# A change to a kernel

A Trainium2 kernel in Tile for eight cores. Each change is traced through the code before it is run; then its result is given, and at the end why.

## The inputs

From the reference program:

~~~python
kernel_name = 'mk_prb_d2_jaxref_r8_00fd4c'
~~~

The reference program's inputs, by name, type and shape, before any split over the cores:

~~~text
L0_attn_query: bfloat16 [2, 512, 256]
L0_attn_w_q: bfloat16 [256, 2048]
L0_attn_b_q: bfloat16 [2048]
L0_attn_w_k: bfloat16 [256, 2048]
L0_attn_b_k: bfloat16 [2048]
L0_attn_w_v: bfloat16 [256, 2048]
L0_attn_b_v: bfloat16 [2048]
L0_attn_w_o: bfloat16 [2048, 256]
L0_attn_b_o: bfloat16 [256]
L0_ffn_sim_matrix: bfloat16 [256, 32]
L0_ffn_gates: bfloat16 [32]
L0_ffn_w_q: bfloat16 [32, 64, 256]
L0_ffn_w_k: bfloat16 [32, 64, 256]
L0_ffn_w_v: bfloat16 [32, 64, 256]
L0_ffn_o_weights: bfloat16 [32, 64, 256]
L1_attn_Wq: bfloat16 [256, 256]
L1_attn_bq: bfloat16 [256]
L1_attn_Wk: bfloat16 [256, 256]
L1_attn_bk: bfloat16 [256]
L1_attn_Wv: bfloat16 [256, 256]
L1_attn_bv: bfloat16 [256]
L1_attn_Wo: bfloat16 [256, 256]
L1_attn_bo: bfloat16 [256]
L1_ffn_gate_weight: bfloat16 [8, 256]
L1_ffn_gate_up_proj: bfloat16 [8, 1024, 256]
L1_ffn_down_proj: bfloat16 [8, 256, 512]
~~~

## The kernel

This version passes the check below.

~~~python
import math
from contextlib import ExitStack, nullcontext
import ml_dtypes
import numpy as np
import concourse.bass as bass
import concourse.tile as tile
from concourse import mybir
from concourse.libnrt import (
    PhysicalAddress,
    get_dma_mask_from_physical,
    logical_to_physical_core_id,
)
BF = mybir.dt.bfloat16
F32 = mybir.dt.float32
U32 = mybir.dt.uint32
POOL = mybir.EngineType.Pool
ALU = mybir.AluOpType
ACTF = mybir.ActivationFunctionType
AX = mybir.AxisListType
NEG = -1e30
C8 = ("core_a", "core_b", "hbm")
C4 = ("core_b", "hbm")
def input_shard_spec():
    return {
        "L0_attn_query": ("core_a", None, None),
        "L0_attn_w_q": (None, C4),
        "L0_attn_b_q": (C4,),
        "L0_attn_w_k": (None, C4),
        "L0_attn_b_k": (C4,),
        "L0_attn_w_v": (None, C4),
        "L0_attn_b_v": (C4,),
        "L0_attn_w_o": (C4, None),
        "L1_ffn_gate_up_proj": (C8, None, None),
        "L1_ffn_down_proj": (C8, None, None),
    }
def _peers(arm):
    base = arm.logical - arm.logical % 8
    res = []
    for r in range(8):
        ph = logical_to_physical_core_id(base + r, arm.node_id_4)
        res.append((PhysicalAddress.from_phys(ph), get_dma_mask_from_physical(arm.pa.phys, ph)))
    return res
def _pick(masks, per):
    taken = 0
    res = [0] * len(masks)
    for k in sorted(range(len(masks)), key=lambda i: bin(masks[i]).count("1")):
        free = [e for e in range(16) if (masks[k] >> e) & 1 and not (taken >> e) & 1][:per]
        assert len(free) == per, (masks, per)
        res[k] = sum(1 << e for e in free)
        taken |= res[k]
    return res
def _consts():
    p = np.arange(128)
    ident = np.eye(128, dtype=np.float32)
    maskd = np.where(p[None, :] > p[:, None], NEG, 0.0).astype(np.float32)
    id2 = (p[:, None] % 64 == np.arange(64)[None, :]).astype(np.float32)
    id32 = (p[:, None] % 32 == np.arange(32)[None, :]).astype(np.float32)
    hm = (p[:, None] // 32 == (np.arange(64) // 16)[None, :]).astype(np.float32)
    blk4 = 0.25 * (p[:, None] // 16 == np.arange(4)[None, :]).astype(np.float32)
    cb = np.concatenate([ident, maskd, id2, id32, hm, blk4], axis=1).astype(ml_dtypes.bfloat16)
    inde = (p[:, None] // 4 == np.arange(32)[None, :]).astype(np.float32)
    tri = (np.arange(32)[None, :] < p[:, None] // 4).astype(np.float32)
    rm = (p[:, None] % 4 == np.arange(4)[None, :]).astype(np.float32)
    iota8 = np.tile(np.arange(8, dtype=np.float32)[None, :], (128, 1))
    par = 0.5 * np.stack([p < 64, p >= 64], axis=1).astype(np.float32)
    id33 = (p[:, None] == np.arange(33)[None, :]).astype(np.float32)
    cf = np.concatenate([inde, tri, rm, iota8, par, id33], axis=1).astype(np.float32)
    c = np.arange(224)
    maske = np.where(c[None, :] - 96 > (p % 32)[:, None], NEG, 0.0).astype(ml_dtypes.bfloat16)
    start = 2 ** (-2 ** (-(math.log2(16) - 3)))
    sl = np.array([start * start**i for i in range(16)], dtype=np.float32)
    parts = []
    rem = sl.astype(np.float64)
    for _ in range(3):
        s = rem.astype(np.float32).astype(ml_dtypes.bfloat16).astype(np.float64)
        parts.append(s)
        rem = rem - s
    qrow = np.zeros((6, 4, 4, 4, 32))
    for k in range(3):
        for g in range(4):
            for h in range(4):
                qrow[k, g, :, h, :] = parts[k][4 * g + h]
                qrow[3 + k, g, :, h, :] = parts[k][4 * g + h]
    krow = np.zeros((6, 2, 4, 2, 4, 32))
    for r in range(4):
        for n in range(4):
            pos = 128 * n + 32 * r + np.arange(32) - 511
            a = -256.0 * ((-pos) // 256)
            krow[0:3, n // 2, :, n % 2, r, :] = a
            krow[3:6, n // 2, :, n % 2, r, :] = pos - a
    qk = np.stack([qrow.reshape(6, 2048), krow.reshape(6, 2048)], axis=1).astype(ml_dtypes.bfloat16)
    return cb, cf, maske, qk
def kernel(tc, ins, outs):
    nc = tc.nc
    PE, ACT, DVE, GP, SP = nc.tensor, nc.scalar, nc.vector, nc.gpsimd, nc.sync
    ET = mybir.EngineType
    I = ins
    x = I["L0_attn_query"]
    out = outs[0]
    cb_np, cf_np, me_np, qk_np = _consts()
    cb_d = nc.inline_tensor(cb_np, name="cbd")
    cf_d = nc.inline_tensor(cf_np, name="cfd")
    me_d = nc.inline_tensor(me_np, name="med")
    qk_d = nc.inline_tensor(qk_np, name="qkd")
    XNS = 2200
    SC0 = 1.0 / math.sqrt(128.0)
    with (
        tc.sbuf_pool(name="sb", bufs=1) as sb,
        tc.sbuf_pool(name="wk", bufs=3) as wk,
        tc.psum_pool(name="psA", bufs=2) as psA,
        tc.psum_pool(name="psB", bufs=2) as psB,
        tc.psum_pool(name="psC", bufs=4) as psC,
        tc.manual_schedule(engines={ET.SP}),
    ):
        def T(shape, dt, name):
            return sb.tile(shape, dt, name=name)
        def two(shape, dt, name):
            return [T(shape, dt, name + "ab"[k]) for k in range(2)]
        recv1 = two([128, 2, 256], BF, "recv1")
        XT = two([128, 2, 2, 8, 32], BF, "XT")
        recvK = two([70, 4, 256], BF, "recvK")
        recvV = two([128, 2, 4, 65], BF, "recvV")
        recv3 = two([128, 4, 256], BF, "recv3")
        recv4 = two([64, 8, 256], BF, "recv4")
        xt = T([128, 4, 256], BF, "xt")
        xr = x[0].rearrange("(n p) c -> p n c", p=128)
        SP.dma_start(out=xt[:, 0:2, :], in_=xr[:, 0:2, :])
        ACT.dma_start(out=xt[:, 2:4, :], in_=xr[:, 2:4, :])
        cb = T([128, 420], BF, "cb")
        ACT.dma_start(out=cb[:], in_=cb_d[:, :])
        cf = T([128, 111], F32, "cf")
        brow = T([8, 128], BF, "brow")
        wsb = {}
        for nm in ("q", "k", "v"):
            wsb[nm] = T([128, 2, 512], BF, "w" + nm)
        SP.dma_start(out=wsb["q"][:], in_=I["L0_attn_w_q"].rearrange("(a p) f -> p a f", p=128))
        ACT.dma_start(out=wsb["k"][:], in_=I["L0_attn_w_k"].rearrange("(a p) f -> p a f", p=128))
        SP.dma_start(out=brow[0:4, :], in_=I["L0_attn_b_q"].rearrange("(h d) -> h d", d=128))
        SP.dma_start(out=brow[4:8, :], in_=I["L0_attn_b_v"].rearrange("(h d) -> h d", d=128))
        SP.dma_start(out=wsb["v"][:], in_=I["L0_attn_w_v"].rearrange("(a p) f -> p a f", p=128))
        simb = T([128, 2, 32], BF, "simb")
        SP.dma_start(out=simb[:], in_=I["L0_ffn_sim_matrix"].rearrange("(a p) e -> p a e", p=128))
        SP.dma_start(out=cf[:], in_=cf_d[:, :])
        gatb = T([128, 32], BF, "gatb")
        SP.dma_start(out=gatb[:], in_=I["L0_ffn_gates"].rearrange("(o e) -> o e", o=1).to_broadcast([128, 32]))
        for k in range(2):
            SP.dma_start(out=recvK[k][64:70].rearrange("p a b -> p (a b)"), in_=qk_d[:, 1, 1024 * k:1024 * k + 1024])
        brow1 = T([8, 64], BF, "brow1")
        for k, nm in enumerate(("bq", "bv")):
            SP.dma_start(out=brow1[4 * k:4 * k + 4, :], in_=I["L1_attn_" + nm].rearrange("(h d) -> h d", d=64))
        gw = T([8, 256], BF, "gw")
        SP.dma_start(out=gw[:], in_=I["L1_ffn_gate_weight"][:, :])
        bo = T([1, 2, 256], BF, "bo")
        SP.dma_start(out=bo[:, 0, :], in_=I["L0_attn_b_o"].rearrange("(o c) -> o c", o=1))
        SP.dma_start(out=bo[:, 1, :], in_=I["L1_attn_bo"].rearrange("(o c) -> o c", o=1))
        guT = T([128, 2, 1024], BF, "guT")
        dpT = T([128, 4, 256], BF, "dpT")
        for a in range(2):
            SP.dma_start_transpose(out=guT[:, a, :], in_=I["L1_ffn_gate_up_proj"][0][:, a * 128:(a + 1) * 128])
        for t in range(4):
            SP.dma_start_transpose(out=dpT[:, t, :], in_=I["L1_ffn_down_proj"][0][:, t * 128:(t + 1) * 128])
        wo = T([128, 4, 256], BF, "wo")
        SP.dma_start(out=wo[:], in_=I["L0_attn_w_o"].rearrange("(h p) f -> p h f", p=128))
        fv = T([128, 16, 256], BF, "fv")
        SP.dma_start(out=fv[:], in_=I["L0_ffn_w_v"].rearrange("e (s h) c -> (e s) h c", s=4))
        fo = T([128, 16, 256], BF, "fo")
        SP.dma_start(out=fo[:], in_=I["L0_ffn_o_weights"].rearrange("e (s h) c -> (e s) h c", s=4))
        jsp = SP.partition_id() % 4
        xo = two([64, 256], BF, "xo")
        xv = x[0].rearrange("(n j i) c -> n j i c", n=4, j=4)
        for n in range(4):
            SP.dma_start(out=xo[n // 2][32 * (n % 2):32 * (n % 2) + 32, :], in_=xv[n, bass.ds(jsp, 1)].rearrange("o i c -> (o i) c"))
        w1q = T([128, 2, 320], BF, "w1q")
        w1k = T([128, 2, 256], BF, "w1k")
        w1v = T([128, 2, 256], BF, "w1v")
        wo1 = T([64, 4, 256], BF, "wo1")
        for t, nm in ((w1k, "Wk"), (w1v, "Wv"), (w1q, "Wq")):
            SP.dma_start(out=t[:, :, 0:256], in_=I["L1_attn_" + nm].rearrange("(a p) f -> p a f", p=128))
        SP.dma_start(out=wo1[:], in_=I["L1_attn_Wo"].rearrange("(g p) f -> p g f", p=64))
        Qz = two([70, 4, 256], BF, "Qz")
        qkv = qk_d[:, 0, :].rearrange("p (g n c) -> p g n c", g=4, n=4)
        for k in range(2):
            SP.dma_start(out=Qz[k][64:70].rearrange("p g (n c) -> p g n c", n=2), in_=qkv[:, :, 2 * k:2 * k + 2, :])
        mask1 = T([128, 128], BF, "mask1")
        SP.dma_start(out=mask1[:], in_=me_d[:, bass.ds(96 - 32 * jsp, 128)])
        jdv = DVE.partition_id() % 4
        ident = cb[:, 0:128]
        maskd = cb[:, 128:256]
        id2 = cb[:, 256:320]
        id32 = cb[:, 320:352]
        hmk = cb[:, 352:416]
        blk4 = cb[0:64, 416:420]
        inde = cf[:, 0:32]
        tri = cf[:, 32:64]
        rm = cf[:, 64:68]
        iota8 = cf[:, 68:76]
        par = cf[:, 76:78]
        id33 = cf[0:33, 78:111]
        GP.memset(recv4[0][:], 0)
        warm = T([1, 1], F32, "warm")
        DVE.memset(warm[:], 0.0)
        ACT.activation(out=warm[:], in_=warm[:], func=ACTF.Exp)
        mh = T([128, 2], F32, "mh")
        GP.memset(mh[:], -0.5)
        mo = T([128, 1], F32, "mo")
        GP.memset(mo[:], -1.0)
        onesb = T([128, 128], BF, "onesb")
        DVE.memset(onesb[:], 1.0)
        onesf = T([128, 128], F32, "onesf")
        DVE.memset(onesf[:], 1.0)
        GP.memset(w1q[:, :, 256:320], 0)
        mv0 = T([128, 4, 2], F32, "mv0")
        rs0 = T([128, 4], F32, "rs0")
        xnb = T([128, 4, 256], BF, "xnb")
        xnT = T([128, 2, 512], BF, "xnT")
        def ln0_stats(hf):
            for t in (2 * hf, 2 * hf + 1):
                st = wk.tile([128, 6], F32, name="bnst")
                DVE.bn_stats(out=st[:], in_=xt[:, t, :])
                DVE.bn_aggr(out=mv0[:, t, :], in_=st[:])
            ve = T([128, 2], F32, "ve0%d" % hf)
            DVE.tensor_scalar(out=ve[:], in0=mv0[:, 2 * hf:2 * hf + 2, 1], scalar1=1e-5, scalar2=None, op0=ALU.add)
            pw = GP.tensor_tensor(out=rs0[:, 2 * hf:2 * hf + 2], in0=ve[:], in1=mh[:], op=ALU.pow)
            if hf == 1:
                with tc.issue_after(pw.ins):
                    GP.memset(recv4[1][:], 0)
        def ln0_norm(hf):
            for t in (2 * hf, 2 * hf + 1):
                DVE.tensor_scalar(out=xnb[:, t, :], in0=xt[:, t, :], scalar1=mv0[:, t, 0:1], scalar2=rs0[:, t:t + 1], op0=ALU.subtract, op1=ALU.mult)
        def ln0_T(hf):
            pt = psB.tile([128, 2, 256], BF, name="tpb", tag="b")
            for a in range(2):
                for t in range(2):
                    PE.transpose(pt[:, a, t * 128:(t + 1) * 128], xnb[:, 2 * hf + t, a * 128:(a + 1) * 128], ident)
            DVE.tensor_copy(out=xnT[:, :, 256 * hf:256 * hf + 256], in_=pt[:])
        bT = T([128, 8], F32, "bT")
        bqs = T([128, 4], F32, "bqs")
        def bias0():
            pb = psC.tile([128, 8], BF, name="pbias", tag="c")
            PE.transpose(pb[:], brow[:], ident[0:8, 0:8])
            DVE.tensor_copy(out=bT[:], in_=pb[:])
            DVE.tensor_scalar(out=bqs[:], in0=bT[:, 0:4], scalar1=SC0, scalar2=None, op0=ALU.mult)
        qT = T([128, 4, 512], BF, "qT")
        kT = T([128, 4, 512], BF, "kT")
        vv = T([128, 4, 4, 129], BF, "vv")
        GP.memset(vv[:, :, :, 128:129], 1.0)
        def qk_proj(h, hf):
            c0 = 256 * hf
            pq = psC.tile([128, 512], F32, name="pq", tag="c")
            for k, nm in enumerate("qk"):
                for a in range(2):
                    PE.matmul(pq[:, 256 * k:256 * k + 256], lhsT=wsb[nm][:, a, h * 128:(h + 1) * 128], rhs=xnT[:, a, c0:c0 + 256], start=a == 0, stop=a == 1)
            yield
            ACT.activation(out=qT[:, h, c0:c0 + 256], in_=pq[:, 0:256], func=ACTF.Identity, bias=bqs[:, h:h + 1], scale=SC0)
            (DVE.tensor_copy if h % 2 else ACT.copy)(out=kT[:, h, c0:c0 + 256], in_=pq[:, 256:512])
            yield
        def v_proj(t):
            pv = psC.tile([128, 512], F32, name="pv", tag="c")
            for a in range(2):
                PE.matmul(pv[:], lhsT=xnT[:, a, t * 128:(t + 1) * 128], rhs=wsb["v"][:, a, :], start=a == 0, stop=a == 1)
            yield
            dst, src = vv[:, t, :, 0:128], pv[:].rearrange("p (h d) -> p h d", h=4)
            ACT.copy(out=dst, in_=src)
            yield
        OT = two([128, 4, 256], BF, "OT")
        class Unit:
            def mx(self):
                self.nm = wk.tile([128, 1], F32, name="nm", bufs=6)
                DVE.tensor_reduce(out=self.nm[:], in_=self.S[:, 0:self.N], axis=AX.X, op=ALU.max, negate=True)
            def e(self):
                N = self.N
                self.P = wk.tile([128, 512], BF, name="P", bufs=5)
                ACT.activation(out=self.P[:, 0:N], in_=self.S[:, 0:N], func=ACTF.Exp, bias=self.nm[:])
            def t1(self):
                N, pp, eng = self.N, self.pp, self.ev
                self.PT = wk.tile([128, 512], BF, name="PT", bufs=4)
                if eng:
                    ACT.copy(out=self.PT[:, 0:N], in_=pp[:, 0:N])
                else:
                    DVE.tensor_copy(out=self.PT[:, 0:N], in_=pp[:, 0:N])
        pos = {}
        sref = {}
        class U0(Unit):
            ev = 0
            def __init__(self, h, n):
                self.h, self.n, self.N = h, n, 128 * (n + 1)
            def s(self):
                h, n, N = self.h, self.n, self.N
                self.S = psA.tile([128, 512], F32, name="S", tag="a")
                sref[h, n] = PE.matmul(self.S[:, 0:N], lhsT=qT[:, h, n * 128:(n + 1) * 128], rhs=kT[:, h, 0:N], start=True, stop=True)
                PE.matmul(self.S[:, N - 128:N], lhsT=ident, rhs=maskd, start=False, stop=True, skip_group_check=True)
            def t0(self):
                pp = psB.tile([128, 512], BF, name="pp", tag="b")
                for kb in range(self.n + 1):
                    PE.transpose(pp[:, kb * 128:(kb + 1) * 128], self.P[:, kb * 128:(kb + 1) * 128], ident)
                self.pp = pp
            def p(self):
                h, n = self.h, self.n
                n2 = n % 2
                if n2 == 0:
                    pos[0] = psC.tile([128, 2, 129], F32, name="po", tag="c")
                po = pos[0]
                for kb in range(n + 1):
                    PE.matmul(po[:, n2, :], lhsT=self.PT[:, kb * 128:(kb + 1) * 128], rhs=vv[:, kb, h, :], start=kb == 0, stop=kb == n)
                if n2:
                    rr = wk.tile([128, 2], F32, name="rr")
                    DVE.reciprocal(out=rr[:], in_=po[:, :, 128])
                    self.O = wk.tile([128, 2, 128], BF, name="On", bufs=3)
                    for k in range(2):
                        ACT.activation(out=self.O[:, k, :], in_=po[:, k, 0:128], func=ACTF.Copy, scale=rr[:, k:k + 1])
            def q(self):
                h, n = self.h, self.n
                if n % 2:
                    pt = psB.tile([128, 2, 128], BF, name="pot", tag="b")
                    for k in range(2):
                        PE.transpose(pt[:, k, :], self.O[:, k, :], ident)
                    dst = OT[n // 2][:, h, :].rearrange("p (j n i) -> p n j i", n=2, j=4)
                    src = pt[:].rearrange("p n (j i) -> p n j i", j=4)
                    if h % 2:
                        ACT.activation(out=dst, in_=src, func=ACTF.Identity, bias=bT[:, 4 + h:5 + h])
                    else:
                        DVE.tensor_scalar(out=dst, in0=src, scalar1=bT[:, 4 + h:5 + h], scalar2=None, op0=ALU.add)
        wvd = T([128, 2, 64], BF, "wvd")
        wodT = T([128, 2, 64], BF, "wodT")
        wod = T([64, 256], BF, "wod")
        cT = T([64, 128], BF, "cT")
        pool_op = [None]
        def gating():
            yield
            rsp = T([128, 4, 2], BF, "rsp")
            GP.tensor_copy(out=rsp[:, :, 0], in_=rs0[:])
            GP.tensor_tensor(out=rsp[:, :, 1], in0=rs0[:], in1=rsp[:, :, 0], op=ALU.subtract)
            mr = T([128, 4], F32, "mr")
            GP.tensor_tensor(out=mr[:], in0=rs0[:], in1=mv0[:, :, 0], op=ALU.mult)
            mrp = T([128, 4, 2], BF, "mrp")
            GP.tensor_copy(out=mrp[:, :, 0], in_=mr[:])
            GP.tensor_tensor(out=mrp[:, :, 1], in0=mr[:], in1=mrp[:, :, 0], op=ALU.subtract)
            sm = T([128, 2, 33], F32, "sm")
            simf = T([128, 2, 32], F32, "simf")
            GP.tensor_copy(out=simf[:], in_=simb[:])
            GP.tensor_tensor(out=sm[:, :, 0:32], in0=simb[:], in1=simb[:], op=ALU.mult)
            yield
            ps = psC.tile([128, 3, 2], F32, name="psr", tag="c")
            for a in range(2):
                for t in range(4):
                    PE.matmul(ps[:, a, :], lhsT=xt[:, t, a * 128:(a + 1) * 128], rhs=rsp[:, t, :], start=t == 0, stop=t == 3)
            for t in range(4):
                PE.matmul(ps[:, 2, :], lhsT=onesb[:], rhs=mrp[:, t, :], start=t == 0, stop=t == 3)
            yield
            s3 = T([128, 3], F32, "s3")
            DVE.tensor_reduce(out=s3[:], in_=ps[:], axis=AX.X, op=ALU.add)
            sr = T([128, 2], F32, "sr")
            GP.tensor_scalar(out=sr[:], in0=s3[:, 0:2], scalar1=s3[:, 2:3], scalar2=None, op0=ALU.subtract)
            GP.tensor_tensor(out=sm[:, :, 32], in0=sr[:], in1=sr[:], op=ALU.mult)
            srb = T([128, 2, 128], F32, "srb")
            for a in range(2):
                DVE.tensor_scalar(out=srb[:, a, :], in0=onesf[:], scalar1=sr[:, a:a + 1], scalar2=None, op0=ALU.mult)
            yield
            pn = psC.tile([128, 72], F32, name="pn", tag="c")
            for a in range(2):
                PE.matmul(pn[0:33, 64:65], lhsT=sm[:, a, :], rhs=onesf[:, 0:1], start=a == 0, stop=a == 1)
            for a in range(2):
                PE.matmul(pn[:, 0:32], lhsT=srb[:, a, :], rhs=simf[:, a, :], start=a == 0, stop=a == 1)
            yield
            nrm = T([33, 1], F32, "nrm")
            DVE.tensor_copy(out=nrm[:], in_=pn[0:33, 64:65])
            lg = T([128, 32], F32, "lg")
            DVE.tensor_copy(out=lg[:], in_=pn[:, 0:32])
            rn = T([33, 1], F32, "rn")
            GP.tensor_tensor(out=rn[:], in0=nrm[:], in1=mh[0:33, 0:1], op=ALU.pow)
            yield
            th = T([128, 32], F32, "th")
            yield
            ACT.activation(out=th[:], in_=gatb[:], func=ACTF.Tanh, scale=0.5)
            dg = T([33, 33], F32, "dg")
            GP.tensor_scalar(out=dg[:], in0=id33, scalar1=rn[:], scalar2=None, op0=ALU.mult)
            yield
            pr = psC.tile([128, 33], F32, name="prn", tag="c")
            PE.matmul(pr[:], lhsT=onesf[0:33, :], rhs=dg[:], start=True, stop=True)
            yield
            GP.tensor_scalar(out=th[:], in0=th[:], scalar1=0.5, scalar2=0.5, op0=ALU.mult, op1=ALU.add)
            rnb = T([128, 33], F32, "rnb")
            DVE.tensor_copy(out=rnb[:], in_=pr[:])
            tt = lambda o, i0, i1, op: GP.tensor_tensor(out=o, in0=i0, in1=i1, op=op)
            col = lambda nm: T([128, 1], F32, nm)
            GP.tensor_scalar(out=lg[:], in0=lg[:], scalar1=rnb[:, 32:33], scalar2=None, op0=ALU.mult)
            tt(lg[:], lg[:], rnb[:, 0:32], ALU.mult)
            tt(lg[:], lg[:], th[:], ALU.subtract)
            gr = T([128, 32], F32, "gr")
            GP.tensor_scalar(out=gr[:], in0=lg[:], scalar1=0.0, scalar2=None, op0=ALU.max)
            tmp = T([128, 32], F32, "gtmp")
            tt(tmp[:], lg[:], inde, ALU.mult)
            mk = T([128, 32], F32, "mk")
            GP.tensor_scalar(out=mk[:], in0=lg[:], scalar1=0.0, scalar2=None, op0=ALU.is_gt)
            yield
            yield
            nM, lc, ina, gc, ec = col("nM"), col("lc"), col("ina"), col("gc"), col("ec")
            DVE.tensor_reduce(out=nM[:], in_=gr[:], axis=AX.X, op=ALU.max, negate=True)
            DVE.tensor_reduce(out=lc[:], in_=tmp[:], axis=AX.X, op=ALU.add)
            yield
            GP.tensor_scalar(out=gc[:], in0=lc[:], scalar1=0.0, scalar2=None, op0=ALU.max)
            GP.tensor_scalar(out=ina[:], in0=nM[:], scalar1=0.0, scalar2=None, op0=ALU.is_ge)
            cg = T([128, 32], F32, "cg")
            GP.tensor_scalar(out=cg[:], in0=lg[:], scalar1=lc[:], scalar2=None, op0=ALU.is_gt)
            ce = T([128, 32], F32, "ce")
            GP.tensor_scalar(out=ce[:], in0=lg[:], scalar1=lc[:], scalar2=None, op0=ALU.is_equal)
            tt(ce[:], ce[:], tri, ALU.mult)
            tt(cg[:], cg[:], ce[:], ALU.add)
            er = T([128, 32], F32, "er")
            ACT.activation(out=er[:], in_=gr[:], func=ACTF.Exp, bias=nM[:])
            yield
            yield
            ACT.activation(out=ec[:], in_=gc[:], func=ACTF.Exp, bias=nM[:])
            tt(er[:], er[:], mk[:], ALU.mult)
            yield
            rank, dn, fb, mc = col("rank"), col("dn"), col("fb"), col("mc")
            DVE.tensor_reduce(out=rank[:], in_=cg[:], axis=AX.X, op=ALU.add)
            DVE.tensor_reduce(out=dn[:], in_=er[:], axis=AX.X, op=ALU.add)
            yield
            GP.tensor_scalar(out=dn[:], in0=ina[:], scalar1=16.0, scalar2=dn[:], op0=ALU.mult, op1=ALU.add)
            GP.tensor_scalar(out=fb[:], in0=rank[:], scalar1=16.0, scalar2=ina[:], op0=ALU.is_lt, op1=ALU.mult)
            GP.tensor_scalar(out=mc[:], in0=lc[:], scalar1=0.0, scalar2=fb[:], op0=ALU.is_gt, op1=ALU.max)
            yield
            DVE.reciprocal(out=dn[:], in_=dn[:])
            GP.tensor_scalar(out=ec[:], in0=ec[:], scalar1=mc[:], scalar2=dn[:], op0=ALU.mult, op1=ALU.mult)
            R = T([128, 4], BF, "R")
            pool_op[0] = GP.tensor_scalar(out=R[:], in0=rm, scalar1=ec[:], scalar2=None, op0=ALU.mult)
            yield
            xoT = T([128, 2, 4, 32], BF, "xoT")
            while (0, 2) not in sref:
                yield
            for k, (src, dst) in enumerate(((fv, wvd), (fo, wodT))):
                pw = psC.tile([128, 2, 16, 4], F32, name="pw", tag="c")
                for a in range(2):
                    for h in range(16):
                      with (tc.issue_after(sref[(0, 2)].ins) if k == a == h == 0 else nullcontext()):
                        PE.matmul(pw[:, a, h, :], lhsT=src[:, h, a * 128:(a + 1) * 128], rhs=R[:], start=True, stop=True)
                    yield
                    if a == 0:
                        DVE.tensor_copy(
                            out=xoT[:, k, :, :],
                            in_=xnT[:, k, :].rearrange("p (n j i) -> p n j i", n=4, j=4)[:, :, bass.ds(jdv, 1), :].rearrange("p n o i -> p n (o i)"),
                        )
                        yield
                DVE.tensor_copy(out=dst[:].rearrange("p a f -> p (a f)"), in_=pw[:].rearrange("p a h s -> p (a h s)"))
                yield
            pz = psC.tile([64, 256], BF, name="pz", tag="c")
            for a in range(2):
                PE.transpose(pz[:, a * 128:(a + 1) * 128], wodT[:, a, :], ident)
            yield
            DVE.tensor_copy(out=wod[:], in_=pz[:])
            yield
            pc = psC.tile([64, 128], F32, name="pc", tag="c")
            for a in range(2):
                PE.matmul(pc[:], lhsT=wvd[:, a, :], rhs=xoT[:, a, :, :].rearrange("p n i -> p (n i)"), start=a == 0, stop=a == 1)
            yield
            DVE.tensor_copy(out=cT[:], in_=pc[:])
            yield
        gwT = T([128, 2, 8], BF, "gwT")
        bT1 = T([64, 8], F32, "bT1")
        def ffn_prep():
            pgw = psC.tile([128, 32], BF, name="pgw", tag="c")
            for a in range(2):
                PE.transpose(pgw[:, 8 * a:8 * a + 8], gw[:, a * 128:(a + 1) * 128], ident[0:8, 0:8])
            PE.transpose(pgw[0:64, 16:24], brow1[:], ident[0:8, 0:8])
            yield
            DVE.tensor_copy(out=gwT[:].rearrange("p a e -> p (a e)"), in_=pgw[:, 0:16])
            DVE.tensor_copy(out=bT1[:], in_=pgw[0:64, 16:24])
            yield
        part = two([128, 2, 256], BF, "part")
        xT1 = two([128, 2, 64], BF, "xT1")
        for k in range(2):
            GP.memset(recvV[k][:, :, :, 64:65], 1.0)
        ysend = two([128, 4, 256], BF, "ysend")
        fin = two([64, 256], BF, "fin")
        x1 = two([64, 256], F32, "x1")
        OTc = two([64, 4, 64], BF, "OTc")
        Dw = two([128, 4, 64], BF, "Dw")
        cc = s1 = s2 = s3 = s4 = None
        stack = ExitStack()
        def open_collective():
            nonlocal cc, s1, s2, s3, s4
            tc.hold_ready_signals([list(range(8))], pool_op[0].ins)
            cc = stack.enter_context(tc.collective(
                replica_groups=[list(range(8))],
                shared_outs=[t[:] for t in (*recv1, *XT, *recv3, *recv4)],
                sems=8,
            ))
            s1, s2, s3, s4 = (cc.sems[2 * k:2 * k + 2] for k in range(4))
        def arms():
            for arm in tc.SwitchCoreId([POOL], n=256):
                yield arm.logical % 8, _peers(arm)
        def xfer(peer, mask, sem, pieces):
            d = lambda ap: bass.Dst(ap, rid=peer.rid, pnc=peer.pnc, write_sem=sem.sem)
            if len(pieces) == 1:
                return bass.RemoteDMATransfer(dma_engine_mask=mask, srcs=[pieces[0][0]], dsts=[d(pieces[0][1])], alu_op=0)
            return bass.RemoteDMATransfer(dma_engine_mask=mask, pieces=[([s], [d(t)]) for s, t in pieces], alu_op=0)
        last_op = [None]
        xtd_op = [None]
        d2_op = [None]
        def out_proj(hf):
            pp = psC.tile([128, 2, 256], F32, name="ppart", tag="c")
            for jp in range(2):
                for h in range(4):
                    last_op[0] = PE.matmul(pp[:, jp, :], lhsT=OT[hf][:, h, jp * 128:(jp + 1) * 128], rhs=wo[:, h, :], start=h == 0, stop=h == 3)
            yield
            ACT.copy(out=part[hf][:], in_=pp[:])
            for me, pr in arms():
                b, m = me - me % 4, me % 4
                ms = _pick([pr[b + k][1] for k in range(4)], 4)
                cc.remote_dma_fused([
                    xfer(pr[b + k][0], ms[k], s1[hf],
                         [(part[hf][64 * (k % 2):64 * (k % 2) + 64, k // 2, :], recv1[hf][64 * (m % 2):64 * (m % 2) + 64, m // 2, :])])
                    for k in range(4)])
            cc.wait_inc(s1[hf], 16, acquire=[recv1[hf][:]], expected_ns=XNS)
            yield
        stash = [None, None]
        def token_chain(hf, quick):
            px = psB.tile([64, 256], F32, name="px", tag="b")
            PE.matmul(px[:], lhsT=onesb[0:1, 0:64], rhs=bo[:, 0, :], start=True, stop=False)
            PE.matmul(px[:], lhsT=cT[:, 64 * hf:64 * hf + 64], rhs=wod[:], start=False, stop=False)
            for r in range(2):
                PE.matmul(px[:], lhsT=id2, rhs=recv1[hf][:, r, :], start=False, stop=r == 1)
            yield
            DVE.tensor_tensor(out=x1[hf][:], in0=px[:], in1=xo[hf][:], op=ALU.add)
            st = wk.tile([64, 6], F32, name="bnst1")
            DVE.bn_stats(out=st[:], in_=x1[hf][:])
            mv = T([64, 2], F32, "mv1%d" % hf)
            DVE.bn_aggr(out=mv[:], in_=st[:])
            ve = T([64, 1], F32, "ve1%d" % hf)
            DVE.tensor_scalar(out=ve[:], in0=mv[:, 1:2], scalar1=1e-5, scalar2=None, op0=ALU.add)
            rs = T([64, 1], F32, "rs1%d" % hf)
            GP.tensor_tensor(out=rs[:], in0=ve[:], in1=mh[0:64, 0:1], op=ALU.pow)
            if not quick:
                yield
                yield
            xh = wk.tile([64, 256], BF, name="xh", bufs=2)
            DVE.tensor_scalar(out=xh[:], in0=x1[hf][:], scalar1=mv[:, 0:1], scalar2=rs[:], op0=ALU.subtract, op1=ALU.mult)
            yield
            pt = psB.tile([128, 2, 64], BF, name="pt1", tag="b")
            for a in range(2):
                PE.transpose(pt[:, a, :], xh[:, a * 128:(a + 1) * 128], ident[0:64, 0:64])
            yield
            DVE.tensor_copy(out=xT1[hf][:], in_=pt[:])
            xTd = wk.tile([128, 2, 2, 64], BF, name="xTd", bufs=2)
            xtd_op[0] = ACT.copy(out=xTd[:], in_=pt[:].unsqueeze(2).to_broadcast([128, 2, 2, 64]))
            for me, pr in arms():
                ms = _pick([pr[k][1] for k in range(8)], 2)
                cc.remote_dma_fused([xfer(pr[k][0], ms[k], s2[hf], [(xT1[hf][:, a, 32 * n:32 * n + 32], XT[hf][:, a, n, me % 4 + 4 * (me // 4 != k // 4), :]) for a in range(2) for n in range(2)]) for k in range(8)])
            cc.wait_inc(s2[hf], 16, acquire=[XT[hf][:]], expected_ns=XNS)
            yield
            pq = psB.tile([128, 4, 64], F32, name="pq1", tag="b")
            for g in range(4):
                for a in range(2):
                    PE.matmul(pq[:, g, :], lhsT=w1q[:, a, g * 64:g * 64 + 128], rhs=xT1[hf][:, a, :], start=a == 0, stop=a == 1)
            yield
            stash[hf] = mv, rs, xh, xTd
            Q1 = wk.tile([64, 4, 64], BF, name="Q1", bufs=2)
            DVE.tensor_tensor(out=Q1[:], in0=pq[0:64, :, :], in1=bT1[:, 0:4].unsqueeze(2).to_broadcast([64, 4, 64]), op=ALU.add)
            for g in range(4):
                (DVE if g < 2 else GP).tensor_tensor(
                    out=Qz[hf][0:64, g, :].rearrange("p (n h i) -> p n h i", n=2, h=4),
                    in0=Q1[:, g, :].rearrange("p (n i) -> p n i", n=2).unsqueeze(2).to_broadcast([64, 2, 4, 32]),
                    in1=blk4.unsqueeze(1).unsqueeze(3).to_broadcast([64, 2, 4, 32]), op=ALU.mult)
            yield
        def router(hf):
            mv, rs, xh, xTd = stash[hf]
            xf = wk.tile([64, 256], F32, name="xf", bufs=2)
            with (tc.issue_after(d2_op[0].ins) if hf else nullcontext()):
                GP.tensor_scalar(out=xf[:], in0=x1[hf][:], scalar1=mv[:, 0:1], scalar2=rs[:], op0=ALU.subtract, op1=ALU.mult)
            xl = wk.tile([64, 256], BF, name="xl", bufs=2)
            GP.tensor_tensor(out=xl[:], in0=xf[:], in1=xh[:], op=ALU.subtract)
            yield
            yield
            pt2 = psB.tile([128, 2, 64], BF, name="pt2", tag="b")
            for a in range(2):
                PE.transpose(pt2[:, a, :], xl[:, a * 128:(a + 1) * 128], ident[0:64, 0:64])
            yield
            xTl = wk.tile([128, 2, 2, 64], BF, name="xTl", bufs=2)
            DVE.tensor_copy(out=xTl[:], in_=pt2[:].unsqueeze(2).to_broadcast([128, 2, 2, 64]))
            yield
            pr_ = psB.tile([128, 8], F32, name="prt", tag="b")
            for k, src in enumerate((xTd, xTl)):
                for a in range(2):
                    PE.matmul(pr_[:], lhsT=src[:, a, :, :].rearrange("p d t -> p (d t)"), rhs=gwT[:, a, :], start=k == 0 and a == 0, stop=k == 1 and a == 1)
            yield
            nm = lambda s: s + str(hf)
            lr = T([128, 8], F32, nm("lr"))
            DVE.tensor_copy(out=lr[:], in_=pr_[:])
            mx = T([128, 8], F32, nm("mx"))
            DVE.max(out=mx[:], in_=lr[:])
            ix = T([128, 8], U32, nm("ix"))
            DVE.max_index(out=ix[:], in_max=mx[:], in_values=lr[:])
            ixf = T([128, 2], F32, nm("ixf"))
            DVE.tensor_copy(out=ixf[:], in_=ix[:, 0:2])
            dl = T([128, 1], F32, nm("dl"))
            DVE.tensor_tensor(out=dl[:], in0=mx[:, 1:2], in1=mx[:, 0:1], op=ALU.subtract)
            yield
            e2 = T([128, 1], F32, nm("e2"))
            with tc.issue_after(xtd_op[0].ins):
                ACT.activation(out=e2[:], in_=dl[:], func=ACTF.Exp)
            yield
            ww = T([128, 2], F32, nm("ww"))
            d2 = T([128, 1], F32, nm("d2"))
            d2_op[0] = GP.tensor_scalar(out=d2[:], in0=e2[:], scalar1=1.0, scalar2=None, op0=ALU.add)
            GP.tensor_tensor(out=ww[:, 0:1], in0=d2[:], in1=mo[:], op=ALU.pow)
            GP.tensor_tensor(out=ww[:, 1:2], in0=e2[:], in1=ww[:, 0:1], op=ALU.mult)
            o1 = T([128, 4, 2], F32, nm("o1"))
            o1f = o1[:].rearrange("p a b -> p (a b)")
            o2 = T([128, 8], F32, nm("o2"))
            GP.tensor_scalar(out=o1f, in0=iota8, scalar1=ixf[:, 0:1], scalar2=ww[:, 0:1], op0=ALU.is_equal, op1=ALU.mult)
            GP.tensor_scalar(out=o2[:], in0=iota8, scalar1=ixf[:, 1:2], scalar2=ww[:, 1:2], op0=ALU.is_equal, op1=ALU.mult)
            GP.tensor_tensor(out=o1f, in0=o1f, in1=o2[:], op=ALU.add)
            os0 = T([128, 4], F32, nm("os0"))
            GP.tensor_scalar(out=os0[:], in0=o1[:, :, 0], scalar1=par[:, 0:1], scalar2=None, op0=ALU.mult)
            os1 = T([128, 4], F32, nm("os1"))
            GP.tensor_scalar(out=os1[:], in0=o1[:, :, 1], scalar1=par[:, 1:2], scalar2=None, op0=ALU.mult)
            GP.tensor_tensor(out=os1[:], in0=os1[:], in1=os0[:], op=ALU.add)
            for ep in range(4):
                GP.tensor_scalar(out=Dw[hf][:, ep, :], in0=id2, scalar1=os1[:, ep:ep + 1], scalar2=None, op0=ALU.mult)
            yield
        def kv(hf):
            pk = psC.tile([128, 2, 256], F32, name="pk1", tag="c")
            for gp in range(2):
                for a in range(2):
                  with (tc.issue_after(last_op[0].ins) if hf == 0 and gp == a == 0 else nullcontext()):
                    PE.matmul(pk[:, gp, :], lhsT=w1k[:, a, gp * 128:(gp + 1) * 128], rhs=XT[hf][:, a, :, 0:4, :], start=a == 0, stop=a == 1)
            pv = psC.tile([128, 2, 256], F32, name="pv1", tag="c")
            for n in range(2):
                for a in range(2):
                  with (tc.issue_after(last_op[0].ins) if hf == 0 and n == a == 0 else nullcontext()):
                    PE.matmul(pv[:, n, :], lhsT=XT[hf][:, a, n, 0:4, :].rearrange("p r i -> p (r i)"), rhs=w1v[:, a, :], start=a == 0, stop=a == 1)
            yield
            rk = recvK[hf][0:64].rearrange("p (a b) c -> p b a c", b=2)
            for k in range(2):
                (DVE.tensor_copy if k else ACT.copy)(out=rk[:, k], in_=pk[64 * k:64 * k + 64])
            ACT.copy(out=recvV[hf][:, :, :, 0:64], in_=pv[:].rearrange("p n (g d) -> p n g d", g=4))
            yield
        def ffn1(hf):
            hT = wk.tile([128, 4, 512], BF, name="hT", bufs=2)
            for it in range(4):
                pgt = psC.tile([128, 512], F32, name="pgt", tag="c")
                with (tc.issue_after(last_op[0].ins) if hf == 0 and it == 0 else nullcontext()):
                  for a in range(2):
                    PE.matmul(pgt[:], lhsT=guT[:, a, it * 128:(it + 1) * 128], rhs=XT[hf][:, a].rearrange("p n s i -> p s n i"), start=a == 0, stop=a == 1)
                put = psC.tile([128, 512], F32, name="put", tag="c")
                for a in range(2):
                    PE.matmul(put[:], lhsT=guT[:, a, 512 + it * 128:512 + (it + 1) * 128], rhs=XT[hf][:, a].rearrange("p n s i -> p s n i"), start=a == 0, stop=a == 1)
                yield
                th = wk.tile([128, 512], BF, name="th", bufs=3)
                ACT.activation(out=th[:], in_=pgt[:], func=ACTF.Tanh, scale=0.5)
                sg = wk.tile([128, 512], BF, name="sg", bufs=3)
                DVE.scalar_tensor_tensor(out=sg[:], in0=th[:], scalar=1.0, in1=pgt[:], op0=ALU.add, op1=ALU.mult)
                DVE.tensor_tensor(out=hT[:, it, :], in0=put[:], in1=sg[:], op=ALU.mult)
                yield
            for rp in range(2):
                py = psC.tile([128, 2, 256], F32, name="py", tag="c")
                for r in range(2):
                    for it in range(4):
                        PE.matmul(py[:, r, :], lhsT=hT[:, it, (2 * rp + r) * 128:(2 * rp + r + 1) * 128], rhs=dpT[:, it, :], start=it == 0, stop=it == 3)
                yield
                ACT.copy(out=ysend[hf][:, 2 * rp:2 * rp + 2, :], in_=py[:])
                if rp == 0:
                    yield
            for me, pr in arms():
                ms = _pick([pr[k][1] for k in range(8)], 2)
                cc.remote_dma_fused([
                    xfer(pr[k][0], ms[k], s3[hf],
                         [(ysend[hf][64 * (k % 2):64 * (k % 2) + 64, (k % 4) // 2 + 2 * (k // 4 != me // 4), :], recv3[hf][64 * (me % 2):64 * (me % 2) + 64, me // 2, :])])
                    for k in range(8)])
            cc.wait_inc(s3[hf], 16, acquire=[recv3[hf][:]], expected_ns=XNS)
            yield
        class U1(Unit):
            @property
            def ev(self):
                return 1
            def __init__(self, g, n):
                self.g, self.n, self.N = g, n, 128 * (n + 1)
            def s(self):
                g, n, N = self.g, self.n, self.N
                hf, n2 = n // 2, n % 2
                self.S = psA.tile([128, 512], F32, name="S1", tag="a")
                for k in range(hf + 1):
                    c1 = 256 if k < hf else N
                    PE.matmul(self.S[:, 256 * k:c1], lhsT=Qz[hf][:, g, n2 * 128:(n2 + 1) * 128], rhs=recvK[k][:, g, 0:c1 - 256 * k], start=True, stop=True)
                PE.matmul(self.S[:, N - 128:N], lhsT=ident, rhs=mask1[:], start=False, stop=True, skip_group_check=True)
            def t0(self):
                pp = psB.tile([128, 512], BF, name="pp1", tag="b")
                for kb in range(self.n + 1):
                    PE.transpose(pp[:, kb * 128:(kb + 1) * 128], self.P[:, kb * 128:(kb + 1) * 128], ident)
                self.pp = pp
            def p(self):
                g, n = self.g, self.n
                hf, n2 = n // 2, n % 2
                if n2 == 0:
                    pos[4] = psC.tile([128, 2, 65], F32, name="po1", tag="c")
                po = pos[4]
                for kb in range(n + 1):
                    PE.matmul(po[:, n2, :], lhsT=self.PT[:, kb * 128:(kb + 1) * 128], rhs=recvV[kb // 2][:, kb % 2, g, :], start=kb == 0, stop=kb == n)
                if n2:
                    rr = wk.tile([128, 2], F32, name="rr1")
                    DVE.reciprocal(out=rr[:], in_=po[:, :, 64])
                    self.O = wk.tile([128, 2, 64], BF, name="Om")
                    for k in range(2):
                        DVE.scalar_tensor_tensor(out=self.O[:, k, :], in0=po[:, k, 0:64], scalar=rr[:, k:k + 1], in1=hmk, op0=ALU.mult, op1=ALU.mult)
            def q(self):
                g, n = self.g, self.n
                if n % 2:
                    pcm = psB.tile([64, 64], F32, name="pcm", tag="b")
                    for k in range(2):
                        PE.matmul(pcm[:, 32 * k:32 * k + 32], lhsT=self.O[:, k, :], rhs=id32, start=True, stop=True)
                    ACT.activation(out=OTc[n // 2][:, g, :], in_=pcm[:], func=ACTF.Identity, bias=bT1[:, 4 + g:5 + g])
        def final(hf):
            pf = psC.tile([64, 256], F32, name="pf", tag="c")
            PE.matmul(pf[:], lhsT=onesb[0:1, 0:64], rhs=bo[:, 1, :], start=True, stop=False)
            for e in range(4):
                PE.matmul(pf[:], lhsT=Dw[hf][:, e, :], rhs=recv3[hf][:, e, :], start=False, stop=False)
            for g in range(4):
                PE.matmul(pf[:], lhsT=OTc[hf][:, g, :], rhs=wo1[:, g, :], start=False, stop=g == 3)
            yield
            DVE.tensor_tensor(out=fin[hf][:], in0=pf[:], in1=x1[hf][:], op=ALU.add)
            for me, pr in arms():
                cc.remote_dma_fused([xfer(pr[0][0], pr[0][1], s4[hf], [(fin[hf][:, :], recv4[hf][:, me, :])])])
                if me == 0:
                    cc.wait_inc(s4[hf], 96, acquire=[recv4[hf][:]], expected_ns=XNS)
            for a in range(2):
                for n in range(2):
                    (ACT if a and hf else SP).dma_start(
                        out=out[a].rearrange("(n j i) c -> n i j c", n=4, j=4)[2 * hf + n],
                        in_=recv4[hf][32 * n:32 * n + 32, 4 * a:4 * a + 4, :])
            yield
        with tc.manual_schedule(engines={ET.PE, ET.DVE, ET.Pool}):
            wz = T([128, 512], BF, "wz")
            DVE.memset(wz[:], 0)
            pz = psC.tile([128, 512], F32, name="warm", tag="c")
            for k in range(10):
                PE.matmul(pz[:], lhsT=wz[:, 0:128], rhs=wz[:], start=True, stop=True)
            ln0_stats(0)
            ln0_stats(1)
            ln0_norm(0)
            ln0_norm(1)
            ln0_T(0)
            bias0()
            for _ in qk_proj(0, 0):
                pass
            ln0_T(1)
        units = [U0(h, n) for h in range(4) for n in (0, 1)] + [U0(h, n) for h in range(4) for n in (2, 3)]
        units += [None] * 5
        units += [U1(g, n) for g in range(4) for n in (0, 1)] + [U1(g, n) for g in range(4) for n in (2, 3)]
        tasks = []
        def call(f, *a):
            def g():
                f(*a)
                yield
            return g()
        def qkv_rest():
            yield from qk_proj(1, 0)
            yield from v_proj(0)
            yield from qk_proj(2, 0)
            yield from v_proj(1)
            yield from qk_proj(3, 0)
            yield from v_proj(2)
            yield from qk_proj(0, 1)
            yield from v_proj(3)
            for h in (1, 2, 3):
                yield from qk_proj(h, 1)
        at = {
            0: [("qkv", ()), ("gating", ())],
            10: [("prep", ())],
            12: [("op", (0,))],
            15: [("tok", (0, False))],
            20: [("op", (1,)), ("kv", (0,))],
            21: [("ffn", (0,))],
            24: [("rt", (0,))],
            23: [("tok", (1, False))],
            27: [("kv", (1,))],
            28: [("ffn", (1,))],
            29: [("rt", (1,))],
            34: [("fin", (0,))],
            41: [("fin", (1,))],
        }
        L = len(units)
        total = L + 4
        def stage(k, nm):
            if 0 <= k < L and units[k] is not None:
                getattr(units[k], nm)()
        opened = []
        def step():
            for t in list(tasks):
                try:
                    next(t)
                except StopIteration:
                    tasks.remove(t)
        r = 0
        while r < total or tasks or r <= max(at):
            for f, a in at.get(r, ()):
                fn = dict(qkv=qkv_rest, gating=gating, prep=ffn_prep, op=out_proj, tok=token_chain, kv=kv, rt=router, ffn=ffn1, fin=final, open=open_collective)[f]
                tasks.append(call(fn, *a) if f == "open" else fn(*a))
            step()
            if pool_op[0] is not None and not opened:
                open_collective()
                opened.append(1)
            stage(r - 1, "mx")
            stage(r - 1, "e")
            stage(r - 3, "p")
            stage(r - 4, "q")
            stage(r, "s")
            stage(r - 2, "t0")
            step()
            stage(r - 2, "t1")
            r += 1
        stack.close()
~~~

## The check

Each version is built for the chip and then run in the instruction-level simulator with its race detector on. The run must end, and the outputs must be finite and agree with the reference within bounds. A version can fail by a data race, a semaphore race, a deadlock, NaN or inf, wrong values, a read of memory that it has not written, or a refusal by the build. The simulator fills memory that was never written with NaN and refuses most reads of bytes that still belong to an earlier tile. Tile gives a tile its slot at its first write; tiles of one tag take their slots in the order in which the code first writes them, while other ready work may be reordered; a deadlock over slots is found when the kernel is built.

## Change 1, to the kernel above

~~~diff
--- before.py
+++ after.py
@@ -427,13 +427,13 @@
             pool_op[0] = GP.tensor_scalar(out=R[:], in0=rm, scalar1=ec[:], scalar2=None, op0=ALU.mult)
             yield
             xoT = T([128, 2, 4, 32], BF, "xoT")
-            while (0, 2) not in sref:
+            while (1, 2) not in sref:
                 yield
             for k, (src, dst) in enumerate(((fv, wvd), (fo, wodT))):
                 pw = psC.tile([128, 2, 16, 4], F32, name="pw", tag="c")
                 for a in range(2):
                     for h in range(16):
-                      with (tc.issue_after(sref[(0, 2)].ins) if k == a == h == 0 else nullcontext()):
+                      with (tc.issue_after(sref[(1, 2)].ins) if k == a == h == 0 else nullcontext()):
                         PE.matmul(pw[:, a, h, :], lhsT=src[:, h, a * 128:(a + 1) * 128], rhs=R[:], start=True, stop=True)
                     yield
                     if a == 0:
~~~

### Trace

1. The diff has two hunks, both in `gating()`. Hunk one: `while (0, 2) not in sref` becomes `(1, 2)`, so the generator resumes at a later trace point. Hunk two: `tc.issue_after(sref[(0, 2)].ins)` becomes `sref[(1, 2)].ins`, a NoSync edge on PE from the score matmul of unit (1,2) to the first `pw` matmul. Touched: tag "c" order in psC (4 slots), `wvd`, `wodT`, `xoT`, `wod`, `cT`. No shape or index changes.

2. When is `sref[1, 2]` set? `units` starts with eight U0 for n in (0,1), indices 0 to 7; then (0,2)=8, (0,3)=9, (1,2)=10, (1,3)=11, up to (3,3)=15. `stage(r, "s")` sets the key at r=8 before and r=10 now. Each r has a `step()` before the stages and one after `s`. The key therefore exists at the second `step()` of r=10. The loop ends; `units[10]` is never None.

3. Does gating reach the while before r=10? From r=0, two yields per r; count the yields before it: start 1, after `simf` 2, psr 3, srb 4, pn 5, rn 6, th 7, 8, dg 9, prn 10, mk 11 and 12, lc 13, er 14 and 15, ec 16, rank 17, mc 18, R 19. The twentieth step, second step of r=9, reaches the while. In the old version `(0,2)` was already set at r=8, so the wait passed at once at r=9 second step. The new one waits: the second step of r=9 yields, the first of r=10 yields, the second of r=10 proceeds. The shift is two steps, one r.

4. Run the rest from r=10 second step (call b). Steps: 10b pw k=0 a=0; 11a xoT copy k=0; 11b pw a=1; 12a copy to `wvd`; 12b pw k=1 a=0. Checking the code: after a=1's yield, `DVE.tensor_copy(out=dst...)` runs, then yield, and the next resume goes to k=1. So 13a xoT k=1; 13b a=1; 14a `wodT` copy; 14b pz transposes; 15a `wod` copy; 15b pc matmuls; 16a `cT` copy; 16b end.

5. Who reads `cT` and `wod`? `token_chain(0)` is appended at r=15: `PE.matmul(px[:], lhsT=cT[...], rhs=wod[:], ...)` runs on its first `next`, at 15a. `tasks` order: gating was appended at r=0 and precedes tok in the list, so at 15a gating writes `wod` and then tok reads `wod` and `cT`. But `cT` is written at 16a, after the read at 15a is traced. Does the old count close this? Old: 9b pw; 10a, 10b, 11a, 11b, 12a, 12b, 13a `wodT`, 13b pz, 14a `wod`, 14b pc, 15a `cT`. Gating first in the list, so `cT` was written just before tok's read at 15a. The old version just fitted, which confirms the counting to one step.

6. Is the yield count robust? `list(tasks)` iterates in append order; qkv first, gating second. The first `next` on gating at 0a reaches the first bare `yield` (number 1), 0b number 2. The n-th step falls at r=(n-1)//2; the 19th is 9a, where yield R stops; the 20th is 9b, reaching the while. Recounting the yields between `rn` and `dg`: one after rn, one after `th = T(...)`, one after dg, which is 7 for th tile allocation. So rn=6, th=7, dg=8, prn=9, mk=10 and 11, lc=12, er=13 and 14, ec=15, rank=16, mc=17, R=18.

7. That corrects step 3: R yields at 8b, and the nineteenth step, 9a, meets the while. Old: key set in 8, so pw at 9a and everything half an r earlier: `cT` at 14b, clear of 15a by one step. The new version is gated by 10's `s` alone: key visible at 10b, so step 4's schedule stands whatever the earlier count, with `cT` at 16a.

8. Recount of the while-onward steps: 10b yields after a=0 matmuls; 11a copy, yield; 11b a=1, yield, 12a dst copy, yield: four steps per k. Eight steps bring 10b through 14a; 14b pz; 15a `wod`; 15b pc; 16a `cT`. Tok's read at 15a precedes it in program order by two steps.

9. What does the read meet? `cT = T([64, 128], BF, "cT")` has no other writer. Tile derives dependencies from trace order, so no RAW edge exists to a later copy; the tile has no earlier write and so no slot, with px reading unwritten bytes. `wod` itself is written in 15a before tok.

10. Tag "c": `pw` and `po` share four slots; `pw` for k=0 is released by its copy before `pw` for k=1, so a slot cycle is not evident. The PE edge points to an earlier traced matmul, no cycle.

11. Ranking: the read of `cT` before any write is certain by trace order, whatever the schedule. The forecast is a read of memory never written, met before any value reaches an output.

Verdict before the run: it reads memory that it has not written, or goes out of bounds (chance of passing: 4 in 100).

### Result

The version read memory that it had not written, or went out of bounds.

~~~text
concourse.bass_interp.WorkerFailure: Worker process crashed during simulation: 1 (exit code 1), 2 (exit code 1), 3 (exit code 1), 4 (exit code 1), 5 (exit code 1), 6 (exit code 1), 7 (exit code 1), 8 (exit code 1)
Worker 1 raised RuntimeError: Attempt to read data for sbuf tensor cT_219 (id: 63) accessed memory that's uninitialized
(The other workers' errors are in this exception's `raised`, and on stderr.)
~~~

## Trying a fix

Steps 8 and 9 found it: the `cT_219` (id: 63) that Worker 1 reads is the `cT` read by `px` at 15a, two steps before its only write at 16a. The token chain must enter no earlier than r=16; `gating` precedes it in `tasks`.

~~~diff
--- before.py
+++ after.py
@@ -769,5 +769,5 @@
             10: [("prep", ())],
             12: [("op", (0,))],
-            15: [("tok", (0, False))],
+            16: [("tok", (0, False))],
             20: [("op", (1,)), ("kv", (0,))],
             21: [("ffn", (0,))],
~~~

At 16a `gating` traces the copy into `cT`, then `token_chain(0)` traces `px`, so the read gains its dependency. The chain then sends at 18b and writes `Qz[0]` at 19b, still before `kv(0)` at 20a and the first `U1` at r=21. The order of sends is unchanged. The new risk is the shifted order of tiles in tag "b", whose slots are released by reads already traced nearby. Chance of passing: 90 in 100.

The patched version passed the check.

The patched version, not run on a chip, passed: the read of `cT` is cured, and no second fault appeared. Change 1's two lines stay; given up is one round between the start of `token_chain(0)` and `kv(0)`. "The token chain must enter no earlier than r=16" holds only while `gating` keeps its yields: dropping two after the while loop, where `cT` would be written at 15a, is another place to mend, untested.

## Why change 1 failed

The deciding rule is Tile's: the Python order in which the generators are stepped is the program order from which dependencies are drawn, so a reader traced before the writer does not wait for it.

Before the change the key `(0, 2)` was set at r=8, the while loop was met at the first step of r=9, and `cT` was written in the second step of r=14, one step before its reader.

On a chip (not run) the matmul would take leftover bytes as `cT` and spoil `px` and `x1`.

The trace in hindsight. Steps 4, 8 and 9 decided it, with step 5's place for the reader. Step 1's "two hunks" is false: the diff is one hunk with two changed lines. Step 3's count is false from "8, dg 9" on, up to "R 19": R's yield is the eighteenth, as the recount in step 6 finds. Its "The twentieth step, second step of r=9, reaches the while" and "passed at once at r=9 second step" are false with it: the nineteenth step, the first of r=9, does. Its "The shift is two steps, one r" is false: the second step of r=10 against the first of r=9 is three steps.

Step 5's "Old: 9b pw" and "15a `cT`" are false: the first step of r=9 and the second of r=14, mended in step 7. Its "13a `wodT`, 13b pz, 14a `wod`, 14b pc" between them is false in the same way: each comes one step earlier, at 12b, 13a, 13b and 14a. Its "`cT` was written just before tok's read at 15a" and "confirms the counting to one step" fall with them. Step 6's "the 19th is 9a, where yield R stops; the 20th is 9b, reaching the while" is false: the eighteenth call, 8b, stops at R's yield, and the nineteenth reaches the while.

Step 10's slot doubt is settled: the build of the failing version finished and its simulation ran, and the patched version passed with the key `(1, 2)` kept.

To carry over. When a change makes a generator wait for a later key, count its remaining yields to its last write and compare that step with the one in which the consumer of that tile first reads it, since a reader traced first gets no dependency on the writer.
